# A change to a kernel

A Trainium2 kernel in raw Bass. Each change is traced through the code before it is run; then its result is given, and at the end why.

## The reference

~~~python
import numpy as np
import jax
import jax.numpy as jnp
def _softmax(x, axis=-1):
    return jax.nn.softmax(x, axis=axis)
def _gelu(x):
    return jax.nn.gelu(x, approximate=True)
def _silu(x):
    return jax.nn.silu(x)
def _sigmoid(x):
    return jax.nn.sigmoid(x)
def _layernorm(x, axis=-1, eps=1e-05):
    m = jnp.mean(x, axis=axis, keepdims=True)
    v = jnp.var(x, axis=axis, keepdims=True)
    return (x - m) / jnp.sqrt(v + eps)
def _scatter_add(tgt, idx, src, axis=0):
    return tgt.at[idx].add(src)
def _segment_sum(src, seg, n):
    return jax.ops.segment_sum(src, seg, n)
kernel_name = 'mk_adj_preln_d1_adj_r2_ef0f2d'
def setup_inputs(seed: int=0):
    np.random.seed(seed)
    _w = jnp.asarray
    def _rec_inputs():
        import jax
        import jax.numpy as jnp
        _gk = jax.random.key(seed)
        x = -0.0005207 + 1.001 * jax.random.normal(jax.random.fold_in(_gk, 1), (8192, 128), jnp.float32)
        _w = (1.0 + jnp.arange(8192, dtype=jnp.float32)) ** (-0.5)
        _w = _w / _w.mean()
        _pij = jnp.clip(0.000244141 * _w[:, None] * _w[None, :], 0.0, 1.0)
        _a = jax.random.uniform(jax.random.fold_in(_gk, 2), (8192, 8192)) < _pij
        _a = jnp.logical_or(_a, jnp.eye(8192, dtype=bool))
        _af = _a.astype(jnp.float32)
        _af = _af * jax.random.uniform(jax.random.fold_in(_gk, 3), (8192, 8192), jnp.float32, 0.05, 1)
        adj = _af
        return (x, adj)
    x, adj = _rec_inputs()
    def _L0_gnn_setup():
        import jax, jax.numpy as jnp
        import numpy as np
        ALPHA = 0.1
        N, F = (8192, 128)
        key = jax.random.key(seed)
        k1, k2, k3 = jax.random.split(key, 3)
        x = jax.random.normal(k1, (N, F), dtype=jnp.float32)
        adj = jax.random.uniform(k2, (N, N), dtype=jnp.float32)
        h = jax.random.normal(k3, (N, F), dtype=jnp.float32)
        return {'x': x, 'adj': adj, 'h': h}
    _L0_gnn_all = _L0_gnn_setup()
    _L0_gnn_in = {k: v for k, v in _L0_gnn_all.items() if k in ('h',)}
    del _L0_gnn_all
    return {'x': x, 'adj': adj, 'L0_gnn_h': _L0_gnn_in['h']}
def reference(x, adj, L0_gnn_h):
    import jax
    import jax.numpy as jnp
    def _L0_gnn_ref(x, adj, h):
        import jax, jax.numpy as jnp
        import numpy as np
        ALPHA = 0.1
        N, F = (8192, 128)
        return (1.0 - ALPHA) * (adj @ x) + ALPHA * h
    h = jnp.maximum(_layernorm(x, axis=-1), 0.0)
    x = x + _L0_gnn_ref(h, adj, L0_gnn_h)
    return x
_drawn_inputs = setup_inputs
def setup_inputs(seed=0):
    import zlib
    import numpy as np
    out = dict(_drawn_inputs(seed))
    spreads = {}
    factors = {}
    for name, (base, spread) in spreads.items():
        noise = np.random.default_rng([zlib.crc32(name.encode()), seed]).standard_normal(out[name].shape)
        drawn = base * np.exp(spread * noise) if base else spread * noise
        out[name] = jnp.asarray(drawn.astype(out[name].dtype))
    for name, factor in factors.items():
        out[name] = (out[name] * factor).astype(out[name].dtype)
    return out
~~~

## The kernel

This version passes the check below.

~~~python
from contextlib import ExitStack
import concourse.bass as bass
from concourse import mybir
F32 = mybir.dt.float32
F32R = mybir.dt.float32r
ALU = mybir.AluOpType
ACT = mybir.ActivationFunctionType
ALPHA = 0.1
EPS = 1e-05
P = 128
BM = 512
TILES_U = 4
SPLIT = (3, 2)
TILES_G = TILES_U * len(SPLIT)
SPLIT_G = sum(SPLIT)
LAST_SPLIT = 1
FIRST = 10
LAST = 15
RING = 8
EARLY = 4
SLOTS = 2
HALF = 4096.0
BELOW = 1.0 - 2.0 ** -13
def gnn_layer(nc, adj_t, x_t, h_t, out_t):
    GROUPS, F = x_t.shape[0], x_t.shape[1]
    BLOCKS, UNITS = adj_t.shape[0], adj_t.shape[1]
    KT = GROUPS * TILES_G
    BT = BM // P
    LAPS = UNITS // RING
    assert F == P and UNITS * TILES_U == KT and BLOCKS * BT == KT and UNITS % RING == 0 and UNITS % len(SPLIT) == 0
    PARTS = [SPLIT[u % len(SPLIT)] for u in range(UNITS)]
    PART0 = [sum(PARTS[:u]) for u in range(UNITS)]
    NSPLIT = PARTS[:-1] + [LAST_SPLIT]
    assert FIRST % SLOTS == 0
    def split_units(i, u):
        return i * UNITS + (u - FIRST)
    with ExitStack() as ctx:
        def sb(name, shape, dt=F32):
            return ctx.enter_context(nc.sbuf_tensor(name, shape, dt))
        def sem(name):
            return ctx.enter_context(nc.semaphore(name))
        x_sb = sb("x_sb", [P, KT, P])
        plain_h = sb("plain_h", [P, KT - sum(PARTS), F])
        h1_sb = sb("h1_sb", [P, sum(PARTS), F], F32R)
        h2_sb = sb("h2_sb", [P, sum(PARTS), F], F32R)
        e_sb = sb("e_sb", [P, sum(PARTS), F], F32R)
        adj_sb = sb("adj_sb", [P, RING, TILES_U, BM])
        early_h = sb("early_h", [P, EARLY * SPLIT_G, F])
        a1_sb = sb("a1_sb", [P, SLOTS, max(SPLIT), BM], F32R)
        a2_sb = sb("a2_sb", [P, SLOTS, max(SPLIT), BM], F32R)
        d_sb = sb("d_sb", [P, SLOTS, max(SPLIT), BM], F32R)
        base_sb = sb("base_sb", [P, BM])
        identity = sb("identity", [P, P])
        small_sb = sb("small_sb", [P, BM])
        out_sb = sb("out_sb", [P, BM])
        stats = sb("stats", [P, TILES_G, 6])
        mean2 = sb("mean2", [P, TILES_G])
        shift = sb("shift", [P, TILES_G])
        gap = sb("gap", [P, TILES_G])
        gap2 = sb("gap2", [P, TILES_G])
        spread = sb("spread", [P, TILES_G])
        within = sb("within", [P, TILES_G])
        var = sb("var", [P, TILES_G])
        std = sb("std", [P, TILES_G])
        rough = sb("rough", [P, TILES_G])
        square = sb("square", [P, TILES_G])
        error = sb("error", [P, TILES_G])
        rstd = sb("rstd", [P, TILES_G])
        large = ctx.enter_context(nc.psum_tensor("large", [P, BM], F32))
        small = ctx.enter_context(nc.psum_tensor("small", [P, BM], F32))
        rows = ctx.enter_context(nc.psum_tensor("rows", [P, 2 * TILES_G, F], F32))
        x_loaded = [sem(f"x_loaded{g}") for g in range(GROUPS)]
        end_loaded = sem("end_loaded")
        adj_loaded = [sem(f"adj_loaded{j}") for j in range(RING)]
        rows_ready = sem("rows_ready")
        cleared = sem("cleared")
        identity_ready = sem("identity_ready")
        base_loaded = sem("base_loaded")
        unit_used = sem("unit_used")
        ln_step = sem("ln_step")
        var_ready = sem("var_ready")
        std_ready = sem("std_ready")
        rstd_ready = sem("rstd_ready")
        scale_ready = sem("scale_ready")
        h_ready = sem("h_ready")
        h1_ready = sem("h1_ready")
        e_ready = sem("e_ready")
        h_split = sem("h_split")
        a1_ready = sem("a1_ready")
        a2_ready = sem("a2_ready")
        d_ready = sem("d_ready")
        a1_free = sem("a1_free")
        small_ready = sem("small_ready")
        small_copied = sem("small_copied")
        large_copied = sem("large_copied")
        base_summed = sem("base_summed")
        partly_summed = sem("partly_summed")
        out_ready = sem("out_ready")
        stored = sem("stored")
        block = ctx.enter_context(nc.Block())
        @block.sync
        def _(sp):
            def load_x(g):
                sp.dma_start(x_sb[:, g * TILES_G:(g + 1) * TILES_G, :], x_t[g]).then_inc(x_loaded[g], 16)
            def load_unit(i, u):
                sp.dma_start(adj_sb[:, u % RING, :, :], adj_t[i, u]).then_inc(adj_loaded[u % RING], 16)
            def load_base(i):
                sp.dma_start(base_sb[:, :], h_t[i]).then_inc(base_loaded, 16)
            x_ahead = {0: [1], 1: [2, 3], 2: [4], 3: [5], 4: [6], 5: [7]}
            load_x(0)
            for u in range(UNITS):
                if u >= RING:
                    sp.wait_ge(unit_used, u - RING + 1)
                load_unit(0, u)
                for g in x_ahead.get(u, []):
                    load_x(g)
            load_base(0)
            def load_block_unit(i, u):
                sp.wait_ge(unit_used, i * UNITS + (u - RING + 1))
                load_unit(i, u)
                if u == RING + 4:
                    sp.wait_ge(out_ready, i)
                    load_base(i)
            with sp.Fori(1, BLOCKS - 1) as i:
                for u in range(UNITS):
                    load_block_unit(i, u)
            for u in range(UNITS - 1):
                load_block_unit(BLOCKS - 1, u)
            sp.wait_ge(unit_used, BLOCKS * UNITS - RING)
            half = TILES_U // 2
            for at, loaded in ((0, adj_loaded[(UNITS - 1) % RING]), (half, end_loaded)):
                sp.dma_start(adj_sb[:, (UNITS - 1) % RING, at:at + half, :],
                             adj_t[BLOCKS - 1, UNITS - 1, :, at:at + half, :]).then_inc(loaded, 16)
        @block.gpsimd
        def _(pool):
            nc.gpsimd.memset(identity[:, :], 0.0).then_inc(cleared, 1)
            pool.wait_ge(cleared, 1)
            nc.gpsimd.affine_select(out=identity[:, :], in_=identity[:, :], compare_op=ALU.not_equal, fill=1.0,
                                    base=0, pattern=[[-1, P]], channel_multiplier=1).then_inc(identity_ready, 1)
            for g in range(GROUPS):
                pool.wait_ge(e_ready, g + 1)
                part = e_sb[:, g * SPLIT_G:(g + 1) * SPLIT_G, :]
                nc.gpsimd.tensor_scalar(part, part.bitcast(F32), HALF, 1.0, ALU.mult, ALU.mult).then_inc(h_split, 1)
        @block.tensor
        def _(pe):
            def turn(g):
                pe.wait_ge(x_loaded[g], 16)
                if g >= 2:
                    pe.wait_ge(h_ready, g - 1)
                for k in range(TILES_G):
                    mm = nc.tensor.transpose(rows[:, g % 2 * TILES_G + k, :], x_sb[:, g * TILES_G + k, :],
                                             identity[:, :])
                mm.then_inc(rows_ready, 1)
            def stationary(u, k):
                if k >= PARTS[u]:
                    return plain_h[:, u * TILES_U - PART0[u] + k - PARTS[u], :]
                return early_h[:, PART0[u] % (EARLY * SPLIT_G) + k, :]
            def split_products(i, u, first, last):
                s, n, count = u % SLOTS, NSPLIT[u], split_units(i, u) + 1
                if first and not isinstance(i, int):
                    pe.wait_ge(small_copied, i)
                pe.wait_ge(a1_ready, count)
                for k in range(n):
                    nc.tensor.matmul(small[:, :], h1_sb[:, PART0[u] + k, :], a1_sb[:, s, k, :],
                                     start=(first and k == 0), stop=False)
                pe.wait_ge(a2_ready, count)
                for k in range(n):
                    mm = nc.tensor.matmul(small[:, :], h2_sb[:, PART0[u] + k, :], a2_sb[:, s, k, :],
                                          start=False, stop=(last and k == n - 1))
                if last:
                    mm.then_inc(small_ready, 1)
                if first and not isinstance(i, int):
                    pe.wait_ge(large_copied, i)
                pe.wait_ge(d_ready, count)
                for k in range(n):
                    mm = nc.tensor.matmul(large[:, :], e_sb[:, PART0[u] + k, :], d_sb[:, s, k, :],
                                          start=(u == 0 and k == 0), stop=False)
                    if k == 0:
                        mm.then_inc(a1_free, 1)
                return mm
            def plain_products(i, u, k0, k1=TILES_U):
                for k in range(k0, k1):
                    mm = nc.tensor.matmul(large[:, :], stationary(u, k), adj_sb[:, u % RING, k, :],
                                          start=(u == 0 and k == 0), stop=(u == UNITS - 1 and k == TILES_U - 1))
                return mm
            def mixed_unit(i, u, first, last):
                loaded = (adj_loaded[u % RING], i * (16 * LAPS) + 16 * (u // RING + 1))
                if first or last:
                    split_products(i, u, first, last)
                    pe.wait_ge(*loaded)
                    mm = plain_products(i, u, NSPLIT[u])
                else:
                    pe.wait_ge(*loaded)
                    plain_products(i, u, NSPLIT[u])
                    mm = split_products(i, u, first, last)
                mm.then_inc(unit_used, 1)
            pe.wait_ge(identity_ready, 1)
            turn(0)
            turn(1)
            for u in range(UNITS):
                if 2 <= u + 1 < GROUPS:
                    turn(u + 1)
                if u % len(SPLIT) == 0:
                    pe.wait_ge(h_ready, u // len(SPLIT) + 1)
                if u < FIRST:
                    pe.wait_ge(adj_loaded[u % RING], 16 * (u // RING + 1))
                    plain_products(0, u, 0).then_inc(unit_used, 1)
                else:
                    if u % len(SPLIT) == 0:
                        pe.wait_ge(h_split, u // len(SPLIT) + 1)
                    mixed_unit(0, u, u == FIRST, u == UNITS - 1)
            with pe.Fori(1, BLOCKS - 1) as i:
                for u in range(UNITS):
                    mixed_unit(i, u, u == 0, u == UNITS - 1)
            pe.wait_ge(small_copied, BLOCKS - 1)
            pe.wait_ge(large_copied, BLOCKS - 1)
            for u in range(LAST):
                mixed_unit(BLOCKS - 1, u, u == 0, u == LAST - 1)
            for u in range(LAST, UNITS):
                pe.wait_ge(adj_loaded[u % RING], (BLOCKS - 1) * (16 * LAPS) + 16 * (u // RING + 1))
                if u < UNITS - 1:
                    plain_products(BLOCKS - 1, u, 0).then_inc(unit_used, 1)
            plain_products(BLOCKS - 1, UNITS - 1, 0, TILES_U // 2)
            pe.wait_ge(end_loaded, 16)
            plain_products(BLOCKS - 1, UNITS - 1, TILES_U // 2).then_inc(unit_used, 1)
        @block.scalar
        def _(act):
            def deviation(g):
                act.wait_ge(var_ready, g + 1)
                nc.scalar.activation(std[:, :], var[:, :], ACT.Sqrt).then_inc(std_ready, 1)
            def normalise(g):
                act.wait_ge(scale_ready, g + 1)
                for k in range(TILES_G):
                    j, t = k // TILES_U, k % TILES_U
                    if t < SPLIT[j]:
                        tile = early_h[:, bass.ds(g % EARLY * SPLIT_G + sum(SPLIT[:j]) + t, 1), :]
                    else:
                        at = j * TILES_U - sum(SPLIT[:j + 1]) + t
                        tile = plain_h[:, bass.ds(g * (TILES_G - SPLIT_G) + at, 1), :]
                    last = nc.scalar.activation(tile, rows[:, bass.ds(g % 2 * TILES_G + k, 1), :], ACT.Relu,
                                                scale=rstd[:, k:k + 1], bias=shift[:, k:k + 1])
                last.then_inc(h_ready, 1)
            def leading_h(g):
                act.wait_ge(h_ready, g + 1)
                nc.scalar.activation(h1_sb[:, bass.ds(g * SPLIT_G, SPLIT_G), :],
                                     early_h[:, bass.ds(g % EARLY * SPLIT_G, SPLIT_G), :], ACT.Copy,
                                     scale=BELOW / HALF).then_inc(h1_ready, 1)
            deviation(0)
            normalise(0)
            with act.Fori(1, EARLY) as g:
                deviation(g)
                leading_h(g - 1)
                normalise(g)
            with act.Fori(EARLY, GROUPS) as g:
                deviation(g)
                leading_h(g - 1)
                act.wait_ge(unit_used, (g - EARLY + 1) * len(SPLIT))
                normalise(g)
            leading_h(GROUPS - 1)
            def copy_small(i):
                act.wait_ge(small_ready, i)
                nc.scalar.activation(small_sb[:, :], small[:, :], ACT.Copy,
                                     scale=(1.0 - ALPHA) * (HALF + 1.0)).then_inc(small_copied, 1)
            def copy_large(i):
                act.wait_ge(unit_used, i * UNITS)
                nc.scalar.activation(out_sb[:, :], large[:, :], ACT.Copy,
                                     scale=1.0 - ALPHA).then_inc(large_copied, 1)
            def store(i):
                act.wait_ge(out_ready, i)
                act.dma_start(out_t[i - 1], out_sb[:, :]).then_inc(stored, 16)
            def leading_part(i, u):
                s, n = u % SLOTS, NSPLIT[u]
                act.wait_ge(adj_loaded[u % RING], i * (16 * LAPS) + 16 * (u // RING + 1))
                act.wait_ge(a1_free, split_units(i, u) + 1)
                nc.scalar.activation(a1_sb[:, s, 0:n, :], adj_sb[:, u % RING, 0:n, :],
                                     ACT.Copy, scale=BELOW).then_inc(a1_ready, 1)
            def rest(i, u):
                if u == 0:
                    copy_small(i)
                if u == 1:
                    copy_large(i)
                if u == 8:
                    store(i)
                if u == UNITS - 1:
                    act.wait_ge(stored, i * 16)
            for u in range(FIRST, UNITS):
                leading_part(0, u)
            with act.Fori(1, BLOCKS - 1) as i:
                for u in range(UNITS):
                    leading_part(i, u)
                    rest(i, u)
            for u in range(UNITS):
                if u < LAST:
                    leading_part(BLOCKS - 1, u)
                rest(BLOCKS - 1, u)
            copy_small(BLOCKS)
            store(BLOCKS)
            act.wait_ge(stored, 16 * BLOCKS)
        @block.vector
        def _(dve):
            dve.sem_inc(a1_free, SLOTS)
            def normalisation(g):
                STEPS = 6
                dve.wait_ge(rows_ready, g + 1)
                for k in range(TILES_G):
                    last = nc.vector.bn_stats(stats[:, k, :], rows[:, bass.ds(g % 2 * TILES_G + k, 1), :])
                last.then_inc(ln_step, 1)
                dve.wait_ge(ln_step, g * STEPS + 1)
                nc.vector.tensor_tensor(gap[:, :], stats[:, :, 1], stats[:, :, 4], ALU.subtract)
                nc.vector.tensor_tensor(spread[:, :], stats[:, :, 2], stats[:, :, 5], ALU.add)
                nc.vector.tensor_tensor(mean2[:, :], stats[:, :, 1], stats[:, :, 4],
                                        ALU.add).then_inc(ln_step, 1)
                dve.wait_ge(ln_step, g * STEPS + 2)
                nc.vector.tensor_scalar(within[:, :], spread[:, :], 1.0 / F, EPS, ALU.mult, ALU.add)
                nc.vector.scalar_tensor_tensor(gap2[:, :], gap[:, :], 0.25, gap[:, :],
                                               ALU.mult, ALU.mult).then_inc(ln_step, 1)
                dve.wait_ge(ln_step, g * STEPS + 3)
                nc.vector.tensor_tensor(var[:, :], within[:, :], gap2[:, :], ALU.add).then_inc(var_ready, 1)
                dve.wait_ge(std_ready, g + 1)
                nc.vector.reciprocal(rough[:, :], std[:, :]).then_inc(ln_step, 1)
                dve.wait_ge(ln_step, g * STEPS + 4)
                nc.vector.tensor_tensor(square[:, :], rough[:, :], rough[:, :], ALU.mult).then_inc(ln_step, 1)
                dve.wait_ge(ln_step, g * STEPS + 5)
                nc.vector.scalar_tensor_tensor(error[:, :], square[:, :], -0.5, var[:, :],
                                               ALU.mult, ALU.mult).then_inc(ln_step, 1)
                dve.wait_ge(ln_step, g * STEPS + 6)
                if not isinstance(g, int):
                    dve.wait_ge(h_ready, g)
                nc.vector.scalar_tensor_tensor(rstd[:, :], error[:, :], 1.5, rough[:, :],
                                               ALU.add, ALU.mult).then_inc(rstd_ready, 1)
                dve.wait_ge(rstd_ready, g + 1)
                nc.vector.scalar_tensor_tensor(shift[:, :], mean2[:, :], -0.5, rstd[:, :],
                                               ALU.mult, ALU.mult).then_inc(scale_ready, 1)
            def trailing_h(g):
                dve.wait_ge(h1_ready, g + 1)
                part = bass.ds(g * SPLIT_G, SPLIT_G)
                h1 = h1_sb[:, part, :].bitcast(F32)
                h = early_h[:, bass.ds(g % EARLY * SPLIT_G, SPLIT_G), :]
                nc.vector.scalar_tensor_tensor(h2_sb[:, part, :], h1, -HALF, h, ALU.mult, ALU.add)
                nc.vector.scalar_tensor_tensor(e_sb[:, part, :], h1, -(HALF + 1.0), h,
                                               ALU.mult, ALU.add).then_inc(e_ready, 1)
            normalisation(0)
            with dve.Fori(1, GROUPS) as g:
                normalisation(g)
                trailing_h(g - 1)
            trailing_h(GROUPS - 1)
            def base(i):
                dve.wait_ge(base_loaded, i * 16 + 16)
                nc.vector.scalar_tensor_tensor(base_sb[:, :], base_sb[:, :], ALPHA, x_sb[:, bass.ds(i * BT, BT), :],
                                               ALU.mult, ALU.add).then_inc(base_summed, 1)
            def finish(i, at_end=False):
                dve.wait_ge(base_summed, i)
                dve.wait_ge(small_copied, i)
                nc.vector.tensor_tensor(base_sb[:, :], base_sb[:, :], small_sb[:, :],
                                        ALU.add).then_inc(partly_summed, 1)
                dve.wait_ge(partly_summed, i)
                if at_end:
                    dve.wait_ge(unit_used, BLOCKS * UNITS)
                    nc.vector.scalar_tensor_tensor(out_sb[:, :], large[:, :], 1.0 - ALPHA, base_sb[:, :],
                                                   ALU.mult, ALU.add).then_inc(out_ready, 1)
                    return
                dve.wait_ge(large_copied, i)
                nc.vector.tensor_tensor(out_sb[:, :], out_sb[:, :], base_sb[:, :],
                                        ALU.add).then_inc(out_ready, 1)
            def trailing_parts(i, u):
                s, n, count = u % SLOTS, NSPLIT[u], split_units(i, u) + 1
                a = adj_sb[:, u % RING, 0:n, :]
                a1 = a1_sb[:, s, 0:n, :].bitcast(F32)
                dve.wait_ge(a1_ready, count)
                if not (isinstance(i, int) and i == 0 and u < FIRST + SLOTS):
                    dve.wait_ge(unit_used, i * UNITS + (u - SLOTS + 1))
                nc.vector.tensor_tensor(a2_sb[:, s, 0:n, :], a, a1, ALU.subtract).then_inc(a2_ready, 1)
                nc.vector.scalar_tensor_tensor(d_sb[:, s, 0:n, :], a1, 1.0 + 1.0 / HALF, a,
                                               ALU.mult, ALU.subtract).then_inc(d_ready, 1)
            for u in range(FIRST, UNITS):
                trailing_parts(0, u)
            base(0)
            with dve.Fori(1, BLOCKS - 1) as i:
                for u in range(UNITS):
                    trailing_parts(i, u)
                    if u == 2:
                        finish(i)
                    if u == 12:
                        base(i)
            for u in range(LAST):
                trailing_parts(BLOCKS - 1, u)
                if u == 2:
                    finish(BLOCKS - 1)
                if u == 12:
                    base(BLOCKS - 1)
            finish(BLOCKS, at_end=True)
def kernel(x, adj, L0_gnn_h):
    import numpy as np
    import concourse.bacc as bacc
    from concourse.bass_utils import run_bass_kernel_spmd
    x, adj, h = (np.asarray(a) for a in (x, adj, L0_gnn_h))
    N, F = x.shape
    blocks, units = N // BM, N // (P * TILES_U)
    def transposed(a, rows):
        return np.ascontiguousarray(a.reshape(-1, rows, F).transpose(0, 2, 1))
    arrays = {
        "adj_t": np.ascontiguousarray(adj.reshape(blocks, BM, units, TILES_U, P).transpose(0, 2, 4, 3, 1)),
        "x_t": transposed(x, TILES_G * P),
        "h_t": transposed(h, BM),
    }
    nc = bacc.Bacc("TRN2", target_bir_lowering=False, num_devices=1,
                   dynamic_dma_scratch_size=1024)
    args = [nc.dram_tensor(name, a.shape, F32, kind="ExternalInput").ap() for name, a in arrays.items()]
    out = nc.dram_tensor("out_t", (blocks, F, BM), F32, kind="ExternalOutput").ap()
    gnn_layer(nc, *args, out)
    r = run_bass_kernel_spmd(nc, [arrays], core_ids=[0])
    return np.ascontiguousarray(r.results[0]["out_t"].transpose(0, 2, 1).reshape(N, F))
~~~

## The check

Each version is built for the chip and then run in the instruction-level simulator with its race detector on. The run must end, and the outputs must be finite and agree with the reference within bounds. A version can fail by a data race, a semaphore race, a deadlock, NaN or inf, wrong values, a read of memory that it has not written, or a refusal by the build. The simulator fills memory that was never written with NaN and refuses most reads of bytes that still belong to an earlier tile.

## Change 1, to the kernel above

~~~diff
--- before.py
+++ after.py
@@ -13,7 +13,7 @@
 SPLIT = (3, 2)
 TILES_G = TILES_U * len(SPLIT)
 SPLIT_G = sum(SPLIT)
-LAST_SPLIT = 1
+FEWER = {10:2,14:2}
 FIRST = 10
 LAST = 15
 RING = 8
@@ -30,7 +30,7 @@
     assert F == P and UNITS * TILES_U == KT and BLOCKS * BT == KT and UNITS % RING == 0 and UNITS % len(SPLIT) == 0
     PARTS = [SPLIT[u % len(SPLIT)] for u in range(UNITS)]
     PART0 = [sum(PARTS[:u]) for u in range(UNITS)]
-    NSPLIT = PARTS[:-1] + [LAST_SPLIT]
+    NSPLIT = [FEWER.get(u, n) for u, n in enumerate(PARTS)]
     assert FIRST % SLOTS == 0
     def split_units(i, u):
         return i * UNITS + (u - FIRST)
@@ -69,6 +69,7 @@
         large = ctx.enter_context(nc.psum_tensor("large", [P, BM], F32))
         small = ctx.enter_context(nc.psum_tensor("small", [P, BM], F32))
         rows = ctx.enter_context(nc.psum_tensor("rows", [P, 2 * TILES_G, F], F32))
+        begin_loaded = sem("begin_loaded")
         x_loaded = [sem(f"x_loaded{g}") for g in range(GROUPS)]
         end_loaded = sem("end_loaded")
         adj_loaded = [sem(f"adj_loaded{j}") for j in range(RING)]
@@ -107,7 +108,9 @@
             def load_base(i):
                 sp.dma_start(base_sb[:, :], h_t[i]).then_inc(base_loaded, 16)
             x_ahead = {0: [1], 1: [2, 3], 2: [4], 3: [5], 4: [6], 5: [7]}
-            load_x(0)
+            half = TILES_G // 2
+            sp.dma_start(x_sb[:, 0:half, :], x_t[0, :, 0:half * P]).then_inc(begin_loaded, 16)
+            sp.dma_start(x_sb[:, half:TILES_G, :], x_t[0, :, half * P:TILES_G * P]).then_inc(x_loaded[0], 16)
             for u in range(UNITS):
                 if u >= RING:
                     sp.wait_ge(unit_used, u - RING + 1)
@@ -144,13 +147,14 @@
         @block.tensor
         def _(pe):
             def turn(g):
-                pe.wait_ge(x_loaded[g], 16)
+                pe.wait_ge(begin_loaded if g == 0 else x_loaded[g], 16)
                 if g >= 2:
-                    pe.wait_ge(h_ready, g - 1)
+                    pe.wait_ge(h_ready, (g - 1) * TILES_G)
                 for k in range(TILES_G):
-                    mm = nc.tensor.transpose(rows[:, g % 2 * TILES_G + k, :], x_sb[:, g * TILES_G + k, :],
-                                             identity[:, :])
-                mm.then_inc(rows_ready, 1)
+                    if g == 0 and k == TILES_G // 2:
+                        pe.wait_ge(x_loaded[0], 16)
+                    nc.tensor.transpose(rows[:, g % 2 * TILES_G + k, :], x_sb[:, g * TILES_G + k, :],
+                                        identity[:, :]).then_inc(rows_ready, 1)
             def stationary(u, k):
                 if k >= PARTS[u]:
                     return plain_h[:, u * TILES_U - PART0[u] + k - PARTS[u], :]
@@ -200,11 +204,12 @@
             for u in range(UNITS):
                 if 2 <= u + 1 < GROUPS:
                     turn(u + 1)
-                if u % len(SPLIT) == 0:
-                    pe.wait_ge(h_ready, u // len(SPLIT) + 1)
                 if u < FIRST:
                     pe.wait_ge(adj_loaded[u % RING], 16 * (u // RING + 1))
-                    plain_products(0, u, 0).then_inc(unit_used, 1)
+                    for k in range(TILES_U):
+                        pe.wait_ge(h_ready, u * TILES_U + k + 1)
+                        mm = plain_products(0, u, k, k + 1)
+                    mm.then_inc(unit_used, 1)
                 else:
                     if u % len(SPLIT) == 0:
                         pe.wait_ge(h_split, u // len(SPLIT) + 1)
@@ -237,11 +242,10 @@
                     else:
                         at = j * TILES_U - sum(SPLIT[:j + 1]) + t
                         tile = plain_h[:, bass.ds(g * (TILES_G - SPLIT_G) + at, 1), :]
-                    last = nc.scalar.activation(tile, rows[:, bass.ds(g % 2 * TILES_G + k, 1), :], ACT.Relu,
-                                                scale=rstd[:, k:k + 1], bias=shift[:, k:k + 1])
-                last.then_inc(h_ready, 1)
+                    nc.scalar.activation(tile, rows[:, bass.ds(g % 2 * TILES_G + k, 1), :], ACT.Relu,
+                                         scale=rstd[:, k:k + 1], bias=shift[:, k:k + 1]).then_inc(h_ready, 1)
             def leading_h(g):
-                act.wait_ge(h_ready, g + 1)
+                act.wait_ge(h_ready, g * TILES_G + TILES_G)
                 nc.scalar.activation(h1_sb[:, bass.ds(g * SPLIT_G, SPLIT_G), :],
                                      early_h[:, bass.ds(g % EARLY * SPLIT_G, SPLIT_G), :], ACT.Copy,
                                      scale=BELOW / HALF).then_inc(h1_ready, 1)
@@ -301,8 +305,8 @@
             dve.sem_inc(a1_free, SLOTS)
             def normalisation(g):
                 STEPS = 6
-                dve.wait_ge(rows_ready, g + 1)
                 for k in range(TILES_G):
+                    dve.wait_ge(rows_ready, g * TILES_G + (k + 1))
                     last = nc.vector.bn_stats(stats[:, k, :], rows[:, bass.ds(g % 2 * TILES_G + k, 1), :])
                 last.then_inc(ln_step, 1)
                 dve.wait_ge(ln_step, g * STEPS + 1)
@@ -325,7 +329,7 @@
                                                ALU.mult, ALU.mult).then_inc(ln_step, 1)
                 dve.wait_ge(ln_step, g * STEPS + 6)
                 if not isinstance(g, int):
-                    dve.wait_ge(h_ready, g)
+                    dve.wait_ge(h_ready, g * TILES_G)
                 nc.vector.scalar_tensor_tensor(rstd[:, :], error[:, :], 1.5, rough[:, :],
                                                ALU.add, ALU.mult).then_inc(rstd_ready, 1)
                 dve.wait_ge(rstd_ready, g + 1)
~~~

### Trace

1. Hunks in order.
- `LAST_SPLIT` is replaced by `FEWER = {10:2,14:2}`.
- `NSPLIT` is now built from `FEWER`; it sets `n` for the split products and `k0` of `plain_products`, so it touches `stationary`, `early_h`, `plain_h`.
- New semaphore `begin_loaded`.
- The load of x group 0 becomes two DMAs, into `x_sb[:, 0:4]` and `x_sb[:, 4:8]`.
- `turn`: `rows_ready` rises per transpose; the `h_ready` wait is scaled by 8; a mid-loop wait on `x_loaded[0]`.
- PE block 0: the per-group `h_ready` wait is removed; units below `FIRST` wait per tile.
- `normalise`: `h_ready` rises per activation; `leading_h` wait scaled.
- `normalisation`: the `rows_ready` wait moves inside the `bn_stats` loop, per tile.
- The DVE `h_ready` wait is scaled by 8.

2. Constants. N = 8192 gives BLOCKS 16, UNITS 16, GROUPS 8, TILES_G 8, KT 64, SPLIT_G 5. `PARTS` = 3,2,3,2,…; `PART0[u]` = 5·(u/2) for even u.

3. NSPLIT. New values: units 10 and 14 have n = 2 (PARTS 3), unit 15 has n = 2 (was 1). Does tile k = 2 of units 10 and 14 find its stationary operand? `stationary(u, k)` with k < PARTS[u] returns `early_h[:, PART0[u] % 20 + k]`. Unit 10: PART0 = 25, slot 5 + 2 = 7. Unit 14: PART0 = 35, slot 15 + 2 = 17. `normalise(g)` writes slots `g % 4 * 5 + …`: group 5 writes 5..9, group 7 writes 15..19. The last writers of `early_h` are groups 4..7, so slot 7 keeps group 5 tile t = 2 (unit 10, k = 2) and slot 17 keeps group 7 tile t = 2 (unit 14, k = 2) for all later blocks. Unit 15 with n = 2 reads `h1_sb[38..39]`, written by `leading_h(7)` over 35..39; plain k = 2, 3 reads `plain_h[60 − 38 + k − 2]` = 22, 23 of 24. In the last block unit 15 runs plain from k = 0 on slots 18, 19, group 7's. The counts of `a1_free`, `a1_ready`, `a2_ready`, `d_ready` are per unit and do not depend on n ≥ 1. Data and indices agree.

4. The split load. `x_t[0]` has shape (128, 1024); `half * P` = 512 columns go into 4 tiles of 128. Each DMA has its own semaphore with 16. `turn(0)` waits `begin_loaded` ≥ 16 before k = 0..3 and `x_loaded[0]` ≥ 16 before k = 4..7. `base(0)` reads `x_sb[:, 0:4]` on DVE after all `normalisation` calls, which waited on `rows_ready` from transposes behind `begin_loaded`. Both halves are covered.

5. The removed `h_ready` wait for u ≥ 10. Unit 10 waits `h_split` ≥ 6, which follows `e_ready` 6, `h1_ready` 6, and `leading_h(5)` waiting `h_ready` ≥ 48, all eight tiles of group 5. Units 12 and 14 do the same with 7 and 8, reaching `h_ready` 56 and 64. Plain reads of `plain_h` and `early_h` in mixed units are thus ordered after their writers. For u < 10, tile k of unit u needs count 4u + k + 1; `normalise(g)` tile k gives 8g + k + 1, and unit u = 2g + j, tile t is k = 4j + t. The counts match; the Trainium skill, PSUM — Partial Sum Buffer, states the ScalarE queue is strict FIFO.

6. Scaled waits. `turn(g)`, g ≥ 2, overwrites the `rows` half of group g − 2 and waits (g − 1)·8, which is all of `normalise(g − 2)`: g = 2 waits 8, g = 7 waits 48. DVE overwrites `rstd` for group g after 8g, all of `normalise(g − 1)`. Deadlock question: `normalise(4)` waits `unit_used` ≥ 2; units 0, 1 need `h_ready` ≤ 8 and `turn(2)` needs 8, met by `normalise(0)`. `turn(7)` at u = 6 needs 48, `normalise(5)` needs `unit_used` 4, already given by unit 3. No cycle forms.

7. PSUM layout of `rows`. Shape [128, 16, 128] fp32: 512 bytes per tile, 8192 bytes per partition. `large` and `small` are 2048 bytes each, so `rows` spans four banks with four tiles per bank: tiles 0..3 in one, 4..7 in the next, 8..11 and 12..15 in the other two. Any placement puts four 512-byte tiles in a 2 KiB bank. Every tile covers all 128 partitions, all four quadrants.

8. The per-tile `rows_ready` wait. In the passing code DVE waits `rows_ready` ≥ g + 1, raised by the last of eight transposes, so both banks of the group are finished before any `bn_stats`. Now `dve.wait_ge(rows_ready, g * TILES_G + (k + 1))` lets `bn_stats(stats[:, 0, :], rows[:, 0])` start at count 1. PE at that time issues the transposes into `rows[:, 1]`, `rows[:, 2]`, `rows[:, 3]` with no wait between them: the only waits in `turn(0)` are `begin_loaded` before k = 0 and `x_loaded[0]` before k = 4, neither raised by DVE. Is the DVE read of tile 0 ordered against the PE writes of tiles 1..3? No semaphore goes from `bn_stats` to PE before those transposes, and the read does not wait for counts 2..4. The bytes differ, the bank and quadrants are the same. The same skill page states that two engines on one bank × quadrant collide even at disjoint columns, with wrong read data and an error status, and that PSUM must be guarded by bank, not by address. The pair is unordered: PE write against DVE read in one bank.

9. The same on later trips. Group 0, k = 4: `bn_stats` waits 5 while tiles 5..7 of that bank are still to be written. Group 1: k = 0 waits 9, with tiles 9..11 pending. Group 7: k = 0 waits 57, tiles 9..11 pending. Only k = 3 and k = 7 wait for a full bank. Six reads of every eight lack the order.

10. Other PSUM pairs. ACT `normalise(g)` reads `rows` after `scale_ready` g + 1, which follows all `bn_stats` of group g and so all eight transposes. PE's `turn(g + 1)` and DVE's reads of group g + 1 use the other two banks. Matmuls into `large` under the per-tile `h_ready` waits write a separate bank. These stay ordered or disjoint.

11. Semaphore values. `h_ready` and `rows_ready` each have one incrementing engine and reach 64; each wait value names one instruction. No new operand type appears, and one semaphore is added.

12. Weighing. Steps 3 to 6, 10 and 11 close. Step 8 leaves an unordered PE write and DVE read in one PSUM bank, present on every schedule and met in group 0, at the first `bn_stats`, before any output is formed. The remaining doubt is whether the detector tracks by bank rather than by byte; the check lists a bank conflict as a race. The forecast is a data race on `rows`.

Verdict before the run: it fails with a data race (chance of passing: 17 in 100).

### Result

The version failed with a data race.

~~~text
PsumBankConflict: PSUM bank conflict (core 0): DVE READ(rows) and the earlier PE WRITE(rows) both use PSUM bank 2, partitions 0-31, and nothing orders them: the earlier instruction is PE instruction #4 and engine DVE is only synchronized with PE instructions through #1.
Prior Instruction I-292 :  PE Matmult out=[dt.float32@rows_set+384:[[2048, 128], [1, 128]]] in=[dt.float32@identity_set:[[128, 128], [1, 128]], dt.float32@x_sb_set+384:[[8192, 128], [1, 128]]] start_tensor_calc=True stop_tensor_calc=True is_transpose=True tile_size=(128, 128) tile_position=(0, 0)  update:S[rows_ready]++1
Current Instruction I-1536 : DVE BNStats wait:S[rows_ready]>=1 out=[dt.float32@stats_set:[[48, 128], [1, 6]]] in=[dt.float32@rows_set:[[2048, 128], [1, 128]]] 
~~~

## Why change 1 failed

Another version passed the same check. Against the failing version:

~~~diff
--- before.py
+++ after.py
@@ -153,8 +153,10 @@
                 for k in range(TILES_G):
                     if g == 0 and k == TILES_G // 2:
                         pe.wait_ge(x_loaded[0], 16)
-                    nc.tensor.transpose(rows[:, g % 2 * TILES_G + k, :], x_sb[:, g * TILES_G + k, :],
-                                        identity[:, :]).then_inc(rows_ready, 1)
+                    mm = nc.tensor.transpose(rows[:, g % 2 * TILES_G + k, :], x_sb[:, g * TILES_G + k, :],
+                                             identity[:, :])
+                    if k % BT == BT - 1:
+                        mm.then_inc(rows_ready, 1)
             def stationary(u, k):
                 if k >= PARTS[u]:
                     return plain_h[:, u * TILES_U - PART0[u] + k - PARTS[u], :]
@@ -306,7 +308,8 @@
             def normalisation(g):
                 STEPS = 6
                 for k in range(TILES_G):
-                    dve.wait_ge(rows_ready, g * TILES_G + (k + 1))
+                    if k % BT == 0:
+                        dve.wait_ge(rows_ready, g * (TILES_G // BT) + (k // BT + 1))
                     last = nc.vector.bn_stats(stats[:, k, :], rows[:, bass.ds(g % 2 * TILES_G + k, 1), :])
                 last.then_inc(ln_step, 1)
                 dve.wait_ge(ln_step, g * STEPS + 1)
~~~

`rows` is `[P, 2 * TILES_G, F]` fp32. That is 512 bytes a tile, so four tiles share a 2 KiB bank.

The change raises `rows_ready` on every transpose and waits `g * TILES_G + (k + 1)` before each `bn_stats`. I-1536 reads tile 0 at `rows_ready>=1`, ordered only after PE instruction #1. I-292, PE instruction #4, writes `rows_set+384`, which is tile 3 (3 × 128 elements), in the same bank 2. The bytes differ, but nothing orders the pair. In the kernel before the change, only the eighth transpose incremented `rows_ready`, so both banks were complete before any read.

The deciding rule comes from the Trainium skill, PSUM — Partial Sum Buffer, and the message agrees with it: two engines on one bank × quadrant collide even at disjoint columns, so the guard goes by bank.

The repair increments only when `k % BT == BT - 1` (k = 3, 7) and waits `g * (TILES_G // BT) + (k // BT + 1)` at k = 0 and 4. `BT` is 4, the number of tiles in a bank, so each read follows its group's last write to its bank. This cures the fault.

A chip could go wrong too (not run): by that page, accesses that overlap in time raise a collision error and readers mostly get wrong data.

The trace in hindsight. Step 8 decided it, with the bank count of step 7: `bn_stats` on tile 0 starts at count 1 while tiles 1..3 of the same bank are still being transposed. One statement was false: step 12 says that the check lists a bank conflict as a race, but the printed check names a data race, not a bank conflict; it is the result that files the `PsumBankConflict` under that name. Step 7 assumed that `rows` starts on a bank boundary, since the placement is not printed. The message supports this for the first bank: offsets 0 and 384 both lie in bank 2. The doubt in step 12, tracking by bank or by byte, is settled, because the checker reports by bank and partitions. The passing version keeps `FEWER`, the split load and the per-tile `h_ready` waits, which agrees in the simulator with steps 3 to 6.

To carry over. When a wait on PSUM results is made finer, from per group to per tile, count how many tiles share a 2 KiB bank. Check that each read by another engine waits for every PE write into that bank that does not itself wait for the read, not only for the write of its own tile.
